# A change to a kernel

A Trainium2 kernel in Tile for eight cores. Each change is traced through the code before it is run; then its result is given, and at the end why.

## The inputs

From the reference program:

~~~python
kernel_name = 'mk_macaron_d2_jaxref_r4_8c5c6d'
~~~

The reference program's inputs, by name, type and shape, before any split over the cores:

~~~text
L0_attn_x: bfloat16 [8, 512, 256]
L0_attn_wq: bfloat16 [256, 256]
L0_attn_wk: bfloat16 [256, 256]
L0_attn_wv: bfloat16 [256, 256]
L0_attn_in_proj_w: bfloat16 [768, 256]
L0_attn_in_proj_b: bfloat16 [768]
L0_attn_out_w: bfloat16 [256, 256]
L0_attn_out_b: bfloat16 [256]
L0_ffn_Wg: bfloat16 [256, 8]
L0_ffn_W1: bfloat16 [8, 256, 1024]
L0_ffn_b1: bfloat16 [8, 1024]
L0_ffn_W2: bfloat16 [8, 1024, 256]
L0_ffn_b2: bfloat16 [8, 256]
L1_attn_w_q: bfloat16 [16, 256, 64]
L1_attn_w_k: bfloat16 [16, 256, 64]
L1_attn_w_v: bfloat16 [16, 256, 64]
L1_attn_w_o: bfloat16 [1024, 256]
L1_ffn_gate_w: bfloat16 [16, 256]
L1_ffn_w1: bfloat16 [16, 256, 128]
L1_ffn_w2: bfloat16 [16, 128, 256]
L1_ffn_w3: bfloat16 [16, 256, 128]
L1_ffn_ws1: bfloat16 [256, 256]
L1_ffn_ws2: bfloat16 [256, 256]
L1_ffn_ws3: bfloat16 [256, 256]
~~~

## The kernel

This version passes the check below.

~~~python
import numpy as np
from concourse import mybir
import concourse.bass as bass
F32 = mybir.dt.float32
F16 = mybir.dt.float16
BF = mybir.dt.bfloat16
ALU = mybir.AluOpType
ACTF = mybir.ActivationFunctionType
AX = mybir.AxisListType
PE = mybir.EngineType.PE
def input_shard_spec():
    return {"L0_attn_x": (("core_a", "core_b", "hbm"), None, None)}
def _tables():
    i = np.arange(128, dtype=np.float32)
    theta = (np.float32(10000.0) ** (np.float32(-2.0) * (i - np.float32(1.0)) / np.float32(256))).astype(np.float32)
    ang = (theta[:, None] * np.arange(512, dtype=np.float32)[None, :]).astype(np.float32)
    cos = np.cos(ang.astype(np.float64)).astype(np.float32)
    sin = np.sin(ang.astype(np.float64)).astype(np.float32)
    r, c = np.arange(64), np.arange(128)
    big = np.float32(-60000.0)
    pA, mA = np.zeros((128, 2, 128), np.float32), np.zeros((128, 2, 128), np.float32)
    for t in range(2):
        seg = c[None, :] - 64 * t == r[:, None]
        pA[0:64, t] = pA[64:128, t] = (seg & (r[:, None] > 0)) | ((c[None, :] >= 64 * (t + 1)) & (r[:, None] == 0))
        mA[0:64, t] = mA[64:128, t] = (seg & (r[:, None] < 63)) | ((c[None, :] < 64 * t) & (r[:, None] == 63))
    pB = np.where((r[:, None] == 0) | (r[:, None] > r[None, :]), big, 0.0).astype(np.float32)
    mB = np.where((r[:, None] == 63) | (r[None, :] > r[:, None]), big, 0.0).astype(np.float32)
    pB, mB = np.concatenate([pB, pB], 0), np.concatenate([mB, mB], 0)
    return cos, sin, np.eye(128, dtype=np.float32), pA.reshape(128, 256), pB, mA.reshape(128, 256), mB
class K:
    def __init__(self, tc, ins, outs):
        self.tc, self.nc, self.ins, self.out = tc, tc.nc, ins, outs[0]
    def load_first(self):
        nc, cp, ins = self.nc, self.cp, self.ins
        x_in = ins["L0_attn_x"]
        xbf = self.xp.tile([128, 4, 256], BF, name="xbf")
        for i in range(4):
            nc.sync.dma_start(out=xbf[:, i, :], in_=x_in[0, i * 128:(i + 1) * 128, :])
        nc.scalar.preload_act_table(ACTF.Gelu)
        cos, sin, eye, pA, pB, mA, mB = _tables()
        c = np.arange(128)
        self.t = {}
        for n, arr in (("eye", eye), ("cos", cos), ("sin", sin), ("pA", pA), ("pB", pB), ("mA", mA), ("mB", mB),
                       ("hm", (c[:, None] // 32 % 2 == np.arange(2)[None, :])), ("msel", (c[:, None, None] % 64 == 32 * np.arange(2)[None, :, None]) & (np.ones((1, 1, 128)) > 0)), ("blk", (c[:, None] // 16 == c[None, :] // 16)), ("sel8", (c[:, None] == 16 * np.arange(8)[None, :]))):
            self.t[n] = nc.inline_tensor(np.ascontiguousarray(arr.astype(np.float32)), name="t_" + n)
        self.idh = cp.tile([128, 128], F16, name="idh")
        self.idb = cp.tile([128, 128], BF, name="idb")
        self.id8 = cp.tile([8, 8], F32, name="id8")
        self.blk = cp.tile([128, 128], BF, name="blk")
        self.sel8 = cp.tile([128, 8], F32, name="sel8")
        nc.gpsimd.dma_start(out=self.idh[:], in_=self.t["eye"][:])
        nc.gpsimd.dma_start(out=self.idb[:], in_=self.t["eye"][:])
        self.wg = cp.tile([128, 2, 8], BF, name="wg")
        nc.scalar.dma_start(out=self.wg[:], in_=ins["L0_ffn_Wg"].rearrange("(k p) e -> p k e", p=128))
        b1n = self.xp.tile([64, 128], BF, name="b1n")
        nc.scalar.dma_start(out=b1n[:], in_=ins["L0_ffn_b1"].rearrange("e (m f) -> (e m) f", f=128))
        nc.scalar.dma_start(out=self.id8[:], in_=self.t["eye"][0:8, 0:8])
        nc.gpsimd.dma_start(out=self.blk[:], in_=self.t["blk"][:])
        nc.scalar.dma_start(out=self.sel8[:], in_=self.t["sel8"][:])
        self.mhalf = cp.tile([128, 4], F32, name="mhalf")
        nc.vector.memset(self.mhalf[:], -0.5)
        self.ones_b = cp.tile([128, 128], BF, name="ones_b")
        nc.vector.memset(self.ones_b[:], 1.0)
        self.ones_f = cp.tile([128, 128], F32, name="ones_f")
        nc.vector.memset(self.ones_f[:], 1.0)
        self.w1 = self.bw.tile([128, 8, 2, 1024], BF, name="w1", tag="w1")
        self.w2 = self.bw.tile([128, 8, 8, 256], BF, name="w2", tag="w2")
        self.b2 = cp.tile([8, 256], BF, name="b2")
        for e in range(8):
            nc.sync.dma_start(out=self.w1[:, e], in_=ins["L0_ffn_W1"][e].rearrange("(k p) f -> p k f", p=128))
        nc.sync.dma_start(out=self.b2[:], in_=ins["L0_ffn_b2"][:, :])
        self.x = cp.tile([128, 4, 256], F32, name="x")
        for i in range(4):
            nc.vector.tensor_copy(self.x[:, i, :], xbf[:, i, :])
        self.b1T = cp.tile([128, 64], F32, name="b1T")
        ps = self.pt.tile([128, 1024], BF, name="psb1", tag="T")
        nc.tensor.transpose(ps[:, 0:64], b1n[:], self.idb[0:64, 0:64])
        nc.vector.tensor_copy(self.b1T[:], ps[:, 0:64])
    def load_dma2(self):
        nc, cp, ins = self.nc, self.cp, self.ins
        self.cos = cp.tile([128, 512], F32, name="cos")
        self.sin = cp.tile([128, 512], F32, name="sin")
        self.pA = cp.tile([128, 2, 128], BF, name="pA")
        self.pB = cp.tile([128, 64], BF, name="pB")
        self.mA = cp.tile([128, 2, 128], BF, name="mA")
        self.mB = cp.tile([128, 64], BF, name="mB")
        nc.sync.dma_start(out=self.cos[:], in_=self.t["cos"][:])
        nc.sync.dma_start(out=self.sin[:], in_=self.t["sin"][:])
        nc.gpsimd.dma_start(out=self.pA[:], in_=self.t["pA"].rearrange("p (s c) -> p s c", s=2))
        nc.gpsimd.dma_start(out=self.pB[:], in_=self.t["pB"][:])
        nc.gpsimd.dma_start(out=self.mA[:], in_=self.t["mA"].rearrange("p (s c) -> p s c", s=2))
        nc.gpsimd.dma_start(out=self.mB[:], in_=self.t["mB"][:])
        self.va = cp.tile([128, 4, 16, 32], F16, name="va")
        nc.vector.memset(self.va[:], 0.0)
        self.hm = cp.tile([128, 2], F32, name="hm")
        nc.gpsimd.dma_start(out=self.hm[:], in_=self.t["hm"][:])
        self.msel = cp.tile([128, 2, 128], F16, name="msel")
        nc.gpsimd.dma_start(out=self.msel[:], in_=self.t["msel"][:])
        self.wn = wn = {}
        for n in ("wq", "wk", "wv"):
            wn[n] = self.sp.tile([128, 2, 256], BF, name="n" + n)
            nc.sync.dma_start(out=wn[n][:], in_=ins["L0_attn_" + n].rearrange("(p two) i -> p two i", two=2))
        self.ipn = self.sp.tile([128, 6, 256], BF, name="ipn")
        nc.sync.dma_start(out=self.ipn[:], in_=ins["L0_attn_in_proj_w"].rearrange("(m p) i -> p m i", p=128))
        self.own = self.sp.tile([128, 2, 256], BF, name="own")
        nc.sync.dma_start(out=self.own[:], in_=ins["L0_attn_out_w"].rearrange("(m p) i -> p m i", p=128))
        self.bb = self.sp.tile([128, 2, 4], BF, name="bb")
        nc.gpsimd.memset(self.bb[:], 0.0)
        for qi in range(2):
            src = ins["L0_attn_in_proj_b"][qi * 256:(qi + 1) * 256].rearrange("(g h d) -> h d g", g=4, h=4)
            for h in range(4):
                nc.sync.dma_start(out=self.bb[h * 32:h * 32 + 16, qi, :], in_=src[h])
        self.vb = cp.tile([1, 256], BF, name="vb")
        nc.sync.dma_start(out=self.vb[:], in_=ins["L0_attn_in_proj_b"][512:768].unsqueeze(0))
        self.ob = cp.tile([1, 256], BF, name="ob")
        nc.sync.dma_start(out=self.ob[:], in_=ins["L0_attn_out_b"][:].unsqueeze(0))
        for e in range(8):
            nc.sync.dma_start(out=self.w2[:, e], in_=ins["L0_ffn_W2"][e].rearrange("(m p) d -> p m d", p=128))
        self.gwn = self.sp.tile([16, 256], BF, name="gwn")
        nc.sync.dma_start(out=self.gwn[:], in_=ins["L1_ffn_gate_w"][:, :])
        c = np.arange(128)
        selL = np.zeros((128, 4, 64), np.float32)
        selB = np.zeros((128, 4, 128), np.float32)
        for s_ in range(4):
            selL[:, s_, s_::4] = 1.0
            selB[s_, s_, 0:64] = 1.0
            selB[64 + s_, s_, 64:128] = 1.0
        tl = nc.inline_tensor(selL.reshape(128, 256), name="t_selL")
        tb = nc.inline_tensor(selB.reshape(128, 512), name="t_selB")
        self.selL = cp.tile([128, 4, 64], BF, name="selL")
        self.selB = cp.tile([128, 4, 128], BF, name="selB")
        nc.gpsimd.dma_start(out=self.selL[:], in_=tl.rearrange("p (s c) -> p s c", s=4))
        nc.gpsimd.dma_start(out=self.selB[:], in_=tb.rearrange("p (s c) -> p s c", s=4))
    def load_ffn1(self):
        nc, ins = self.nc, self.ins
        F = self.bw.tile([128, 16384], BF, name="fw", tag="w1")
        self.f1 = F[:, 0:4096].rearrange("p (e k f) -> p e k f", k=2, f=128)
        self.f3 = F[:, 4096:8192].rearrange("p (e k f) -> p e k f", k=2, f=128)
        self.f2 = F[:, 8192:12288].rearrange("p (e d) -> p e d", d=256)
        self.s1, self.s3, self.s2 = (F[:, 12288 + 512 * i:12800 + 512 * i].rearrange("p (k f) -> p k f", k=2) for i in range(3))
        for t, n in ((self.s1, "ws1"), (self.s3, "ws3"), (self.s2, "ws2")):
            nc.sync.dma_start(out=t, in_=ins["L1_ffn_" + n].rearrange("(k p) f -> p k f", p=128))
        for e4 in range(4):
            sl = slice(4 * e4, 4 * e4 + 4)
            for t, n in ((self.f1, "w1"), (self.f3, "w3")):
                for dk in range(2):
                    nc.sync.dma_start(out=t[:, sl, dk, :], in_=ins["L1_ffn_" + n][sl, dk * 128:(dk + 1) * 128, :].rearrange("e p f -> p e f"))
            nc.sync.dma_start(out=self.f2[:, sl], in_=ins["L1_ffn_w2"][sl].rearrange("e p d -> p e d"))
    def load_attn1(self):
        nc, ins = self.nc, self.ins
        A = self.bw.tile([128, 16384], BF, name="aww", tag="w2")
        self.aw = {}
        for i, n in enumerate(("q", "k", "v")):
            t = A[:, 2048 * i:2048 * (i + 1)].rearrange("p (k h c) -> p k h c", k=2, c=64)
            for dk in range(2):
                nc.sync.dma_start(out=t[:, dk], in_=ins["L1_attn_w_" + n][:, dk * 128:(dk + 1) * 128, :].rearrange("h p c -> p h c"))
            self.aw[n] = t
        self.awo = A[:, 6144:8192].rearrange("p (k d) -> p k d", d=256)
        nc.sync.dma_start(out=self.awo, in_=ins["L1_attn_w_o"].rearrange("(k p) d -> p k d", p=128))
    def prep_attn0(self):
        nc, cp = self.nc, self.cp
        self.wT = {}
        owp = self.sp.tile([128, 2, 16, 32], BF, name="owp")
        nc.vector.memset(owp[:], 0.0)
        nc.gpsimd.tensor_copy(owp[:, :, :, 0:16], self.own.rearrange("p m (h d) -> p m h d", d=16)[:])
        for n in ("wq", "wk", "wv"):
            ps = self.pt.tile([128, 2, 2, 128], BF, name="psw", tag="T")
            for dk in range(2):
                for eo in range(2):
                    nc.tensor.transpose(ps[:, dk, eo, :], self.wn[n][:, eo, dk * 128:(dk + 1) * 128], self.idb[:])
            t = cp.tile([128, 2, 2, 128], BF, name="T" + n)
            nc.vector.tensor_copy(t[:], ps[:])
            self.wT[n] = t
            yield
        for qi, n in enumerate(("q", "k")):
            t = cp.tile([128, 2, 16, 32], BF, name="ip" + n)
            nc.vector.memset(t[:], 0.0)
            ps = self.pt.tile([128, 2, 2, 128], BF, name="psw", tag="T")
            for eo in range(2):
                for m in range(2):
                    nc.tensor.transpose(ps[:, eo, m, :], self.ipn[:, 2 * qi + m, eo::2], self.idb[:])
            nc.vector.tensor_scalar(out=t[:, :, :, 0:16], in0=ps.rearrange("p e m (h d) -> p e (m h) d", d=16)[:],
                                    scalar1=0.25 if n == "q" else 1.0, scalar2=None, op0=ALU.mult)
            self.wT["ip" + n] = t
            yield
        t = cp.tile([128, 2, 256], BF, name="ipv")
        ps = self.pt.tile([128, 2, 2, 128], BF, name="psw", tag="T")
        for eo in range(2):
            for m in range(2):
                nc.tensor.transpose(ps[:, eo, m, :], self.ipn[:, 4 + m, eo::2], self.idb[:])
        nc.vector.tensor_copy(t[:], ps.rearrange("p e m o -> p e (m o)")[:])
        self.wT["ipv"] = t
        yield
        t = cp.tile([128, 4, 256], BF, name="owT")
        ps = self.pt.tile([128, 4, 2, 128], BF, name="psw2", tag="T")
        for g in range(4):
            for m in range(2):
                nc.tensor.transpose(ps[:, g, m, :], owp.rearrange("p m h d -> p m (h d)")[:, m, g * 128:(g + 1) * 128], self.idb[:])
        nc.vector.tensor_copy(t[:], ps.rearrange("p g m o -> p g (m o)")[:])
        self.wT["ow"] = t
        yield
        self.bq = cp.tile([128, 4], F32, name="bq")
        self.bk = cp.tile([128, 4], F32, name="bk")
        nc.vector.tensor_scalar(out=self.bq[:], in0=self.bb[:, 0, :], scalar1=0.25, scalar2=None, op0=ALU.mult)
        nc.vector.tensor_copy(self.bk[:], self.bb[:, 1, :])
        self.gwT = cp.tile([128, 2, 16], BF, name="gwT")
        ps = self.pt.tile([128, 2, 16], BF, name="psg", tag="T")
        for dk in range(2):
            nc.tensor.transpose(ps[:, dk, :], self.gwn[:, dk * 128:(dk + 1) * 128], self.idb[0:16, 0:16])
        nc.vector.tensor_copy(self.gwT[:], ps[:])
    def ln_hl(self, lo=True, keep=False):
        nc, sp = self.nc, self.sp
        xn = sp.tile([128, 4, 256], F32, name="xn", tag="xn")
        xh = sp.tile([128, 4, 256], F16, name="xh", tag="xh")
        xhT = sp.tile([128, 2, 512], F16, name="xhT", tag="xhT")
        st = sp.tile([128, 4, 6], F32, name="st", tag="st")
        mv = sp.tile([128, 4, 2], F32, name="mv", tag="mv")
        ve = sp.tile([128, 4], F32, name="ve", tag="ve")
        rs = sp.tile([128, 4], F32, name="rs", tag="rs")
        nb = sp.tile([128, 4], F32, name="nb", tag="nb")
        if lo:
            xl = sp.tile([128, 4, 256], F16, name="xl", tag="xl")
            xlT = sp.tile([128, 2, 512], F16, name="xlT", tag="xlT")
        for i in range(4):
            h = slice(i, i + 1)
            nc.vector.bn_stats(out=st[:, i, :], in_=self.x[:, i, :])
            nc.vector.bn_aggr(out=mv[:, i, :], in_=st[:, i, :])
            nc.vector.tensor_scalar(out=ve[:, h], in0=mv[:, i, 1:2], scalar1=1e-5, scalar2=None, op0=ALU.add)
            nc.gpsimd.tensor_tensor(out=rs[:, h], in0=ve[:, h], in1=self.mhalf[:, h], op=ALU.pow)
        for i in range(4):
            h = slice(i, i + 1)
            nc.vector.tensor_scalar(out=xh[:, i, :], in0=self.x[:, i, :], scalar1=mv[:, i, 0:1], scalar2=rs[:, h],
                                    op0=ALU.subtract, op1=ALU.mult)
            ps = self.pt.tile([128, 2, 128], F16, name="psxh", tag="T")
            for dk in range(2):
                nc.tensor.transpose(ps[:, dk, :], xh[:, i, dk * 128:(dk + 1) * 128], self.idh[:])
            (nc.scalar.copy if i % 2 == 0 else nc.vector.tensor_copy)(xhT[:, :, i * 128:(i + 1) * 128], ps[:])
            if lo or keep:
                nc.vector.scalar_tensor_tensor(out=nb[:, h], in0=mv[:, i, 0:1], scalar=-1.0, in1=rs[:, h], op0=ALU.mult, op1=ALU.mult)
                nc.scalar.activation(xn[:, i, :], self.x[:, i, :], ACTF.Identity, scale=rs[:, h], bias=nb[:, h])
        if lo:
            for i in range(4):
                nc.vector.tensor_tensor(out=xl[:, i, :], in0=xn[:, i, :], in1=xh[:, i, :], op=ALU.subtract)
                ps = self.pt.tile([128, 2, 128], F16, name="psxl", tag="T")
                for dk in range(2):
                    nc.tensor.transpose(ps[:, dk, :], xl[:, i, dk * 128:(dk + 1) * 128], self.idh[:])
                nc.scalar.copy(xlT[:, :, i * 128:(i + 1) * 128], ps[:])
            return xhT, xlT
        return xn, xhT
    def topk(self, xhT, xlT, res):
        nc, sp, tc = self.nc, self.sp, self.tc
        pk = self.pk
        zl = pk.tile([8, 512], F32, name="zl", tag="K")
        n = 0
        for src in (xhT, xlT):
            for dk in range(2):
                nc.tensor.matmul(zl[:], lhsT=self.wg[:, dk, :], rhs=src[:, dk, :], start=n == 0, stop=n == 3)
                n += 1
        ST = sp.tile([8, 512], F32, name="ST", tag="ST")
        nc.scalar.activation(ST[:], zl[:], ACTF.Tanh, scale=0.5)
        nc.vector.tensor_scalar(out=ST[:], in0=ST[:], scalar1=0.5, scalar2=0.5, op0=ALU.mult, op1=ALU.add)
        Sm = sp.tile([128, 32], F32, name="Sm", tag="Sm")
        nc.scalar.dma_start(out=Sm[:], in_=ST.rearrange("e (c j) -> e c j", j=32)[:])
        ev = self.ev
        with tc.collective(replica_groups=[list(range(8))], shared_outs=[ev[:]], sems=1) as cc:
            (recv,) = cc.sems
            inc = cc.remote_dma_broadcast_einops(ev[:], Sm[:], remote_sem=recv, repeat="R p f -> S p R f")
            cc.wait_inc(recv, inc, acquire=[ev[:]])
        yield
        Sp = pk.tile([128, 4, 8], F32, name="Sp", tag="K")
        for i in range(4):
            nc.tensor.transpose(Sp[:, i, :], ST[:, i * 128:(i + 1) * 128], self.id8[:])
        S = sp.tile([128, 4, 8], F32, name="S", tag="S")
        nc.vector.tensor_copy(S[:], Sp[:])
        thr = sp.tile([128, 1], F32, name="thr", tag="thr")
        nc.vector.memset(thr[:], 0.5)
        evf = ev.rearrange("p r j -> p (r j)")
        yield
        NIT = 24
        for it in range(NIT):
            cmp = sp.tile([128, 256], BF, name="cmp", tag="cmp")
            cn = sp.tile([128, 1], BF, name="cn", tag="cn")
            with nc.allow_low_precision(reason="counts up to 256 are exact"):
                nc.vector.tensor_scalar(out=cmp[:], in0=evf[:], scalar1=thr[:, 0:1], scalar2=None, op0=ALU.is_ge, op1=ALU.add, accum_out=cn[:])
            tot = pk.tile([128, 1], F32, name="tot", tag="K")
            nc.tensor.matmul(tot[:], lhsT=self.blk[:], rhs=cn[:], start=True, stop=True)
            u = sp.tile([128, 1], F32, name="u", tag="u")
            last = it == NIT - 1
            s = 2.0 ** -(it + 2) if not last else 2.0 ** -(it + 1)
            nc.vector.tensor_scalar(out=u[:], in0=tot[:], scalar1=1023.5, scalar2=2.0 * s if not last else s, op0=ALU.is_ge, op1=ALU.mult)
            nc.vector.scalar_tensor_tensor(out=thr[:], in0=u[:], scalar=-s, in1=thr[:], op0=ALU.add, op1=ALU.add)
            yield
        t8 = sp.tile([128, 8], F32, name="t8", tag="t8")
        nc.vector.tensor_scalar(out=t8[:], in0=self.sel8[:], scalar1=thr[:, 0:1], scalar2=None, op0=ALU.mult)
        tb = pk.tile([128, 8], F32, name="tb", tag="K")
        nc.tensor.matmul(tb[:], lhsT=self.ones_f[:], rhs=t8[:], start=True, stop=True)
        tbs = sp.tile([128, 8], F32, name="tbs", tag="tbs")
        nc.vector.tensor_copy(tbs[:], tb[:])
        coef = sp.tile([128, 4, 8], F32, name="coef", tag="coef")
        nc.vector.tensor_tensor(out=coef[:], in0=S[:], in1=tbs.unsqueeze(1).to_broadcast([128, 4, 8]), op=ALU.is_ge)
        nc.vector.scalar_tensor_tensor(out=coef[:], in0=coef[:], scalar=0.5, in1=S[:], op0=ALU.mult, op1=ALU.mult)
        coefh = sp.tile([128, 4, 8], F16, name="coefh", tag="coefh")
        nc.vector.tensor_copy(coefh[:], coef[:])
        yield
        ctp = pk.tile([8, 4, 128], F16, name="ctp", tag="K")
        for i in range(4):
            nc.tensor.transpose(ctp[:, i, :], coefh[:, i, :], self.idh[:])
        cT = sp.tile([8, 4, 128], F16, name="cT", tag="cT")
        nc.vector.tensor_copy(cT[:], ctp[:])
        res["coef"], res["cT"] = coef, cT
        yield
    def ffn0(self, first):
        nc, sp, tc = self.nc, self.sp, self.tc
        with tc.psum_pool(name="pt", bufs=2, reuse_waits="tile") as self.pt, tc.psum_pool(name="pk", bufs=1, reuse_waits="tile") as self.pk, \
                tc.psum_pool(name="ph", bufs=3, reuse_waits="tile") as ph, tc.psum_pool(name="po", bufs=2, reuse_waits="tile") as po:
            if first:
                self.load_first()
            else:
                tc.keep_in_program_order(nc.scalar.preload_act_table(ACTF.Gelu))
            xhT, xlT = self.ln_hl()
            if first:
                self.load_dma2()
            res = {}
            tk = self.topk(xhT, xlT, res)
            hs = []
            blk = 0
            prep = self.prep_attn0() if first else None
            def w2tile(i):
                psb = self.pk.tile([128, 256], F32, name="psb", tag="K")
                nc.tensor.matmul(psb[:], lhsT=res["cT"][:, i, :], rhs=self.b2[:], start=True, stop=True)
                for e in range(8):
                    ps = (po.tile([128, 256], F32, name="pso", tag="O") if e % 2 else ph.tile([128, 256], F32, name="pso", tag="H"))
                    for m in range(8):
                        nc.tensor.matmul(ps[:], lhsT=hs[e][:, m, i * 128:(i + 1) * 128], rhs=self.w2[:, e, m, :], start=m == 0, stop=m == 7)
                    if e == 0:
                        nc.vector.tensor_tensor(out=self.x[:, i, :], in0=psb[:], in1=self.x[:, i, :], op=ALU.add)
                    nc.vector.scalar_tensor_tensor(out=self.x[:, i, :], in0=ps[:], scalar=res["coef"][:, i, e:e + 1], in1=self.x[:, i, :],
                                                   op0=ALU.mult, op1=ALU.add)
            with tc.manual_schedule(engines={PE}):
                for e in range(8):
                    h = self.hp.tile([128, 8, 512], BF, name="h%d" % e)
                    for m in range(8):
                        ps = ph.tile([128, 512], F32, name="psh", tag="H")
                        for dk in range(2):
                            nc.tensor.matmul(ps[:], lhsT=self.w1[:, e, dk, m * 128:(m + 1) * 128], rhs=xhT[:, dk, :], start=dk == 0, stop=dk == 1)
                        nc.scalar.activation(h[:, m, :], ps[:], ACTF.Gelu, bias=self.b1T[:, e * 8 + m:e * 8 + m + 1])
                        blk += 1
                        if blk in (2, 8) or (blk >= 15 and blk % 2):
                            next(tk, None)
                        if first and blk >= 40 and blk % 3 == 0:
                            next(prep, None)
                    hs.append(h)
                for _ in tk:
                    pass
                if first:
                    for _ in prep:
                        pass
                else:
                    self.load_ffn1()
                w2tile(0)
            for i in range(1, 4):
                w2tile(i)
    def attn0(self):
        nc, sp, ap, tc = self.nc, self.sp, self.ap, self.tc
        NLE = "natural_log_exp_and_others"
        with tc.psum_pool(name="pt", bufs=2, reuse_waits="tile") as self.pt, tc.psum_pool(name="pr", bufs=3, reuse_waits="tile") as pr:
            tc.keep_in_program_order(nc.scalar.preload_act_table_set(NLE))
            xhT, xlT = self.ln_hl()
            y = {}
            va = self.va
            with tc.manual_schedule(engines={PE, mybir.EngineType.Pool, mybir.EngineType.Activation}):
                for n in ("wq", "wk"):
                    ps = pr.tile([128, 2, 512], F32, name="psr", tag="R")
                    for eo in range(2):
                        c = 0
                        for src in (xhT, xlT):
                            for dk in range(2):
                                nc.tensor.matmul(ps[:, eo, :], lhsT=self.wT[n][:, dk, eo, :], rhs=src[:, dk, :], start=c == 0, stop=c == 3)
                                c += 1
                    t1 = ap.tile([128, 2, 512], F32, name="t1", tag="t1")
                    t2 = ap.tile([128, 2, 512], F32, name="t2", tag="t2")
                    yh = ap.tile([128, 2, 512], BF, name="yh" + n, tag="yh" + n)
                    yf = ap.tile([128, 2, 512], F32, name="yf", tag="yf" + n)
                    yl = ap.tile([128, 2, 512], BF, name="yl" + n, tag="yl" + n)
                    for eo in range(2):
                        nc.vector.tensor_tensor(out=t1[:, eo, :], in0=ps[:, eo, :], in1=self.cos[:], op=ALU.mult)
                        nc.vector.tensor_tensor(out=t2[:, eo, :], in0=ps[:, 1 - eo, :], in1=self.sin[:], op=ALU.mult)
                        op = ALU.add if eo == 0 else ALU.subtract
                        nc.vector.tensor_tensor(out=yf[:, eo, :], in0=t1[:, eo, :], in1=t2[:, eo, :], op=op)
                        nc.scalar.copy(yh[:, eo, :], yf[:, eo, :])
                        nc.gpsimd.tensor_tensor(out=yl[:, eo, :], in0=yf[:, eo, :], in1=yh[:, eo, :], op=ALU.subtract)
                    y[n] = (yh, yl)
                ps = pr.tile([128, 2, 512], F32, name="psr", tag="R")
                for eo in range(2):
                    for dk in range(2):
                        nc.tensor.matmul(ps[:, eo, :], lhsT=self.wT["wv"][:, dk, eo, :], rhs=xhT[:, dk, :], start=dk == 0, stop=dk == 1)
                vf = ap.tile([128, 2, 512], F32, name="vf", tag="vf")
                v1 = ap.tile([128, 2, 512], F32, name="v1", tag="v1")
                v2 = ap.tile([128, 2, 512], F32, name="v2", tag="v2")
                yv = ap.tile([128, 2, 512], F16, name="yv", tag="yv")
                nc.scalar.copy(vf[:], ps[:])
                for eo in range(2):
                    nc.gpsimd.tensor_tensor(out=v1[:, eo, :], in0=vf[:, eo, :], in1=self.cos[:], op=ALU.mult)
                    nc.gpsimd.tensor_tensor(out=v2[:, eo, :], in0=vf[:, 1 - eo, :], in1=self.sin[:], op=ALU.mult)
                    nc.gpsimd.tensor_tensor(out=yv[:, eo, :], in0=v1[:, eo, :], in1=v2[:, eo, :], op=ALU.add if eo == 0 else ALU.subtract)
            y["wv"] = (yv,)
        with tc.psum_pool(name="pa", bufs=3, reuse_waits="tile") as pa, tc.psum_pool(name="pb2", bufs=1, reuse_waits="tile") as pb:
            T4 = lambda n, dt=F16: ap.tile([128, 4, 512], dt, name=n)
            kh, kl = T4("kh"), T4("kl")
            qh = [T4("qh%d" % x) for x in range(2)]
            ql = [T4("ql%d" % x) for x in range(2)]
            mT = T4("mT")
            oT = T4("oT")
            Ms = [ap.tile([128, 4, 128], F16, name="M%d" % k) for k in range(2)]
            for k in range(2):
                nc.gpsimd.memset(Ms[k][:], 0.0)
            def inproj(g):
                for n, src, bias in (("q", "wq", self.bq), ("k", "wk", self.bk)):
                    w = self.wT["ip" + n].rearrange("p e h d -> p e (h d)")
                    ps = pb.tile([128, 512], F32, name="psq", tag="po" if n == "q" else "pl")
                    c = 0
                    for s in y[src]:
                        for eo in range(2):
                            nc.tensor.matmul(ps[:], lhsT=w[:, eo, g * 128:(g + 1) * 128], rhs=s[:, eo, :], start=c == 0, stop=c == 3)
                            c += 1
                    if n == "k":
                        nc.scalar.activation(kh[:, g, :], ps[:], ACTF.Identity, bias=bias[:, g:g + 1])
                        nc.vector.scalar_tensor_tensor(out=kl[:, g, :], in0=ps[:], scalar=bias[:, g:g + 1], in1=kh[:, g, :], op0=ALU.add, op1=ALU.subtract)
                    else:
                        th = ap.tile([128, 512], F16, name="th", tag="th%d" % (g % 2))
                        tl = ap.tile([128, 512], F16, name="tl", tag="tl%d" % (g % 2))
                        nc.scalar.activation(th[:], ps[:], ACTF.Identity, bias=bias[:, g:g + 1])
                        for x in range(2):
                            nc.vector.tensor_scalar(out=qh[x][:, g, :], in0=th[:], scalar1=self.hm[:, x:x + 1], scalar2=None, op0=ALU.mult)
                        nc.vector.scalar_tensor_tensor(out=tl[:], in0=ps[:], scalar=bias[:, g:g + 1], in1=th[:], op0=ALU.add, op1=ALU.subtract)
                        for x in range(2):
                            nc.gpsimd.tensor_scalar(out=ql[x][:, g, :], in0=tl[:], scalar1=self.hm[:, x:x + 1], scalar2=None, op0=ALU.mult)
            def vproj():
                for i in range(4):
                    ps = pb.tile([128, 256], F32, name="psv", tag=("po", "pl")[i % 2])
                    for eo in range(2):
                        nc.tensor.matmul(ps[:], lhsT=y["wv"][0][:, eo, i * 128:(i + 1) * 128], rhs=self.wT["ipv"][:, eo, :], start=eo == 0, stop=False)
                    nc.tensor.matmul(ps[:], lhsT=self.ones_b[0:1, :], rhs=self.vb[:], start=False, stop=True)
                    nc.vector.tensor_copy(va[:, i, :, 0:16], ps.rearrange("p (h d) -> p h d", d=16)[:])
            def mtile(g, i, x):
                N = (i + 1) * 128
                ps = pa.tile([128, 2, 512], F32, name="psm", tag="A")
                for a in range(2):
                    r = slice(64 * a, 64 * a + 64)
                    nc.tensor.matmul(ps[:, a, 0:N], lhsT=qh[x][r, g, i * 128:(i + 1) * 128], rhs=kh[r, g, 0:N], start=True, stop=True)
                for t in range(2):
                    for a in range(2):
                        r = slice(64 * a, 64 * a + 64)
                        c0 = i * 128 + 64 * t
                        nc.tensor.matmul(ps[:, a, c0:c0 + 64], lhsT=self.mA[r, t, :], rhs=self.mB[r, :], start=False, stop=True, skip_group_check=True)
                c0 = 32 * x
                nc.vector.tensor_reduce(out=Ms[g % 2][:, i, c0:c0 + 65:64], in_=ps[:, :, 0:N], axis=AX.X, op=ALU.max, negate=True)
                if i == 3 and x == 1:
                    pend_end.append([g, 2])
            def maxend(g):
                mt = pa.tile([128, 2, 1024], F16, name="mt", tag="A")
                for i in range(4):
                    nc.tensor.transpose(mt[:, 0, i * 128:(i + 1) * 128], Ms[g % 2][:, i, :], self.idh[:])
                nc.scalar.copy(mT[:, g, :], mt[:, 0, 0:512])
            acc = {}
            def pv(g, kt, Ps):
                q0 = kt * 128
                if kt == 0:
                    acc[g] = (pb.tile([128, 512], F32, name="po", tag="po"), pb.tile([128, 512], F32, name="pl", tag="pl"))
                po, pl = acc[g]
                for t, lh in ((po, None), (pl, self.ones_b[:, 0:32])):
                    for j in range(4):
                        r = slice(32 * j, 32 * j + 32)
                        nc.tensor.matmul(t[r, q0:512], lhsT=va[:, kt, g * 4 + j, :] if lh is None else lh, rhs=Ps[j % 2][:, j // 2, q0:512],
                                         start=kt == 0, stop=kt == 3, tile_position=(0, 32 * j), skip_group_check=True)
                if kt == 3:
                    R = ap.tile([128, 512], F32, name="R", tag="t1")
                    nc.scalar.activation(R[:], pl[:], ACTF.Ln)
                    nc.scalar.activation(R[:], R[:], ACTF.Exp, scale=-1.0)
                    nc.vector.tensor_tensor(out=oT[:, g, :], in0=po[:], in1=R[:], op=ALU.mult)
            def ptile(g, kt, jj):
                q0 = kt * 128
                ps = pa.tile([128, 2, 512], F32, name="pss", tag="A")
                for n, (kt_, qt_) in enumerate(((kh, qh[jj]), (kl, qh[jj]), (kh, ql[jj]), (None, mT))):
                    for a in range(2):
                        r = slice(64 * a, 64 * a + 64)
                        nc.tensor.matmul(ps[:, a, q0:512], lhsT=self.msel[r, jj, :] if kt_ is None else kt_[r, g, q0:q0 + 128], rhs=qt_[r, g, q0:512],
                                         start=n == 0, stop=n == 3)
                for t in range(2):
                    for a in range(2):
                        r = slice(64 * a, 64 * a + 64)
                        c0 = q0 + 64 * t
                        nc.tensor.matmul(ps[:, a, c0:c0 + 64], lhsT=self.pA[r, t, :], rhs=self.pB[r, :], start=False, stop=True, skip_group_check=True)
                P = self.Pp.tile([128, 2, 512], BF, name="P", tag="P")
                nc.scalar.activation(P[:, :, q0:512], ps[:, :, q0:512], ACTF.Exp)
                return P
            pend_end = []
            mlist = [(g, i, jj) for g in range(4) for i in range(4) for jj in range(2)]
            plist = [(g, kt, jj) for g in range(4) for kt in range(4) for jj in range(2)]
            def nextm():
                if mlist:
                    mtile(*mlist.pop(0))
                for e in pend_end:
                    e[1] -= 1
                if pend_end and (pend_end[0][1] <= 0):
                    maxend(pend_end.pop(0)[0])
            with tc.manual_schedule(engines={PE}):
                inproj(0)
                for n in range(12):
                    if n in (3, 6, 9):
                        inproj(n // 3)
                    if n == 10:
                        vproj()
                    nextm()
                prev, cur = None, []
                for n, (g, kt, jj) in enumerate(plist):
                    cur.append(ptile(g, kt, jj))
                    nextm()
                    if jj == 1:
                        if prev is not None:
                            pv(*prev)
                        prev, cur = (g, kt, cur), []
                pv(*prev)
        with tc.psum_pool(name="pz", bufs=2, reuse_waits="tile") as pz:
            for i in range(4):
                ps = pz.tile([128, 256], F32, name="psx", tag="Z")
                for g in range(4):
                    nc.tensor.matmul(ps[:], lhsT=oT[:, g, i * 128:(i + 1) * 128], rhs=self.wT["ow"][:, g, :], start=g == 0, stop=False)
                nc.tensor.matmul(ps[:], lhsT=self.ones_b[0:1, :], rhs=self.ob[:], start=False, stop=True)
                nc.vector.tensor_tensor(out=self.x[:, i, :], in0=ps[:], in1=self.x[:, i, :], op=ALU.add)
    def ffn1(self):
        nc, sp, fp, tc = self.nc, self.sp, self.fp, self.tc
        with tc.psum_pool(name="pt", bufs=2, reuse_waits="tile") as self.pt, tc.psum_pool(name="pf", bufs=2, reuse_waits="tile") as pf, \
                tc.psum_pool(name="py", bufs=1, reuse_waits="tile") as py:
            self.ffn1_body(pf, py)
    def ffn1_body(self, pf, py):
        nc, sp, fp, tc = self.nc, self.sp, self.fp, self.tc
        tc.keep_in_program_order(nc.scalar.preload_act_table(ACTF.Exp))
        _, xT = self.ln_hl(lo=False)
        zl = self.pt.tile([128, 4, 16], F32, name="zl1", tag="T")
        for i in range(4):
            for dk in range(2):
                nc.tensor.matmul(zl[:, i, :], lhsT=xT[:, dk, i * 128:(i + 1) * 128], rhs=self.gwT[:, dk, :], start=dk == 0, stop=dk == 1)
        T = lambda n, sh=[128, 4, 16], dt=F32: sp.tile(sh, dt, name=n, tag=n)
        nm = T("g_nm", [128, 4])
        nc.vector.tensor_reduce(out=nm[:], in_=zl[:], axis=AX.X, op=ALU.max)
        ze = T("g_ze")
        nc.vector.tensor_tensor(out=ze[:], in0=zl[:], in1=nm.unsqueeze(2).to_broadcast([128, 4, 16]), op=ALU.subtract)
        nc.scalar.activation(ze[:], ze[:], ACTF.Exp)
        sm = T("g_sm", [128, 4])
        nc.vector.tensor_reduce(out=sm[:], in_=ze[:], axis=AX.X, op=ALU.add)
        nc.vector.reciprocal(sm[:], sm[:])
        sc = T("g_sc")
        nc.vector.tensor_tensor(out=sc[:], in0=ze[:], in1=sm.unsqueeze(2).to_broadcast([128, 4, 16]), op=ALU.mult)
        gs = T("g_gs", [128, 16])
        nc.vector.tensor_reduce(out=gs[:], in_=sc.rearrange("p i (g k) -> p (i g) k", k=4)[:], axis=AX.X, op=ALU.max)
        g4 = gs.rearrange("p (i g) -> p i g", g=4)
        gr = T("g_gr", [128, 4, 4, 4])
        nc.vector.tensor_tensor(out=gr[:], in0=g4.unsqueeze(2).to_broadcast([128, 4, 4, 4]), in1=g4.unsqueeze(3).to_broadcast([128, 4, 4, 4]), op=ALU.is_gt)
        gc = T("g_gc", [128, 16])
        nc.vector.tensor_reduce(out=gc[:], in_=gr.rearrange("p i a b -> p (i a) b")[:], axis=AX.X, op=ALU.add)
        nc.vector.tensor_scalar(out=gc[:], in0=gc[:], scalar1=1.5, scalar2=None, op0=ALU.is_lt)
        ms = T("g_ms")
        nc.vector.tensor_tensor(out=ms.rearrange("p i (g k) -> p (i g) k", k=4)[:], in0=sc.rearrange("p i (g k) -> p (i g) k", k=4)[:],
                                in1=gc.unsqueeze(2).to_broadcast([128, 16, 4]), op=ALU.mult)
        t8 = T("g_t8", [128, 4, 8])
        for i in range(4):
            nc.vector.max(out=t8[:, i, :], in_=ms[:, i, :])
        mk = T("g_mk")
        nc.vector.tensor_tensor(out=mk[:], in0=ms[:], in1=t8[:, :, 3:4].to_broadcast([128, 4, 16]), op=ALU.is_ge)
        cb = T("g_cb", [128, 4, 16], BF)
        nc.vector.tensor_tensor(out=cb[:], in0=ms[:], in1=mk[:], op=ALU.mult)
        ctp = self.pt.tile([16, 4, 128], BF, name="ctp1", tag="T")
        for i in range(4):
            nc.tensor.transpose(ctp[:, i, :], cb[:, i, :], self.idb[:])
        cT = T("g_cT", [16, 512], BF)
        nc.vector.tensor_copy(cT[:], ctp.rearrange("e i t -> e (i t)")[:])
        cd = self.dp.tile([16, 512], BF, name="cd", tag="cd")
        nc.sync.dma_start(out=cd[:], in_=cT[:])
        cbc = self.cbp.tile([128, 16, 512], BF, name="cbc", tag="cbc")
        for e in range(16):
            nc.sync.dma_start(out=cbc[:, e, :], in_=cd[e:e + 1, :].to_broadcast([128, 512]))
        ypa = py.tile([128, 2, 512], F32, name="ypa", tag="Y")
        order = [("s", 0), ("s", 1)] + [("e", e) for e in range(16)]
        def second(n, a2, w2):
            for i in range(4):
                nc.tensor.matmul(ypa[:, i // 2, (i % 2) * 256:(i % 2) * 256 + 256], lhsT=a2[:, i * 128:(i + 1) * 128], rhs=w2,
                                 start=n == 0 and i % 2 == 0, stop=n == len(order) - 1, skip_group_check=True)
        pend = []
        for n, (kind, e) in enumerate(order):
            p1 = pf.tile([128, 512], F32, name="p1", tag="P1")
            p3 = pf.tile([128, 512], F32, name="p3", tag="P3")
            for dk in range(2):
                w = self.s1[:, dk, e * 128:(e + 1) * 128] if kind == "s" else self.f1[:, e, dk, :]
                nc.tensor.matmul(p1[:], lhsT=w, rhs=xT[:, dk, :], start=dk == 0, stop=dk == 1)
            for dk in range(2):
                w = self.s3[:, dk, e * 128:(e + 1) * 128] if kind == "s" else self.f3[:, e, dk, :]
                nc.tensor.matmul(p3[:], lhsT=w, rhs=xT[:, dk, :], start=dk == 0, stop=dk == 1)
            sg = fp.tile([128, 512], BF, name="sg", tag="sg")
            nc.scalar.activation(sg[:], p1[:], ACTF.Silu)
            a = fp.tile([128, 512], BF, name="a", tag="a")
            nc.vector.tensor_tensor(out=a[:], in0=p3[:], in1=sg[:], op=ALU.mult)
            if kind == "e":
                a2 = fp.tile([128, 512], BF, name="a2", tag="a2")
                (nc.gpsimd if e % 4 else nc.vector).tensor_tensor(out=a2[:], in0=a[:], in1=cbc[:, e, :], op=ALU.mult)
                pend.append((n, a2, self.f2[:, e, :]))
            else:
                pend.append((n, a, self.s2[:, e, :]))
            if len(pend) > 4:
                second(*pend.pop(0))
        for p in pend:
            second(*p)
        nc.vector.scalar_tensor_tensor(out=self.x.rearrange("p (a b) d -> p a (b d)", a=2)[:], in0=ypa[:], scalar=0.5,
                                       in1=self.x.rearrange("p (a b) d -> p a (b d)", a=2)[:], op0=ALU.mult, op1=ALU.add)
    def attn1(self):
        nc, sp, ap, tc = self.nc, self.sp, self.ap, self.tc
        with tc.psum_pool(name="pt", bufs=2, reuse_waits="tile") as self.pt, tc.psum_pool(name="pq", bufs=4, reuse_waits="tile") as pq:
            tc.keep_in_program_order(nc.scalar.preload_act_table(ACTF.Exp))
            xn, xT = self.ln_hl(lo=False, keep=True)
            nc.gpsimd.tensor_tensor(out=self.x[:], in0=self.x[:], in1=xn[:], op=ALU.add)
            qk = {n: ap.tile([128, 8, 512], BF, name="a1" + n, tag="a1" + n) for n in ("q", "k")}
            for m in range(8):
                for n in ("q", "k"):
                    w = self.aw[n].rearrange("p k h c -> p k (h c)")
                    ps = pq.tile([128, 512], F32, name="psq1", tag="Q")
                    for dk in range(2):
                        nc.tensor.matmul(ps[:], lhsT=w[:, dk, m * 128:(m + 1) * 128], rhs=xT[:, dk, :], start=dk == 0, stop=dk == 1)
                    (nc.vector.tensor_copy if n == "q" else nc.scalar.copy)(qk[n][:, m, :], ps[:])
            v = ap.tile([128, 4, 1024], BF, name="a1v", tag="a1v")
            w = self.aw["v"].rearrange("p k h c -> p k (h c)")
            for c in range(2):
                for i in range(4):
                    ps = pq.tile([128, 512], F32, name="psv1", tag="Q")
                    for dk in range(2):
                        nc.tensor.matmul(ps[:], lhsT=xT[:, dk, i * 128:(i + 1) * 128], rhs=w[:, dk, c * 512:(c + 1) * 512], start=dk == 0, stop=dk == 1)
                    nc.vector.tensor_copy(v[:, i, c * 512:(c + 1) * 512], ps[:])
        zT = ap.tile([128, 8, 512], BF, name="zT", tag="zT")
        zu = zT
        with tc.psum_pool(name="pa", bufs=2, reuse_waits="tile") as pa, tc.psum_pool(name="pb", bufs=1, reuse_waits="tile") as pb, \
                tc.psum_pool(name="pz", bufs=2, reuse_waits="tile") as pz:
            pls = [pb.tile([128, 512], F32, name="pl%d" % hf, tag="pl%d" % hf) for hf in range(2)]
            pos = {}
            def pv(hp, kt, P):
                if kt == 0:
                    pos[hp] = pz.tile([128, 512], F32, name="po1", tag="po")
                for t in (0, 1):
                    for j in range(2):
                        r = slice(64 * j, 64 * j + 64)
                        h = hp * 2 + j
                        if t == 0:
                            nc.tensor.matmul(pos[hp][r, :], lhsT=v[:, kt, h * 64:(h + 1) * 64], rhs=P[:, j, :], start=kt == 0, stop=kt == 3,
                                             tile_position=(0, 64 * j), skip_group_check=True)
                        else:
                            nc.tensor.matmul(pls[hp // 4][r, :], lhsT=self.selL[:, hp % 4, :], rhs=P[:, j, :], start=kt == 0 and hp % 4 == 0,
                                             stop=kt == 3 and hp % 4 == 3, tile_position=(0, 64 * j), skip_group_check=True)
                if kt == 3:
                    nc.vector.tensor_copy(zu[:, hp, :], pos[hp][:])
            def norm(hf):
                R = ap.tile([128, 512], F32, name="R", tag="R")
                nc.vector.reciprocal(R[:], pls[hf][:])
                Rb = ap.tile([128, 512], BF, name="Rb", tag="Rb")
                nc.vector.tensor_copy(Rb[:], R[:])
                for s4 in range(4):
                    hp = hf * 4 + s4
                    ps = pz.tile([128, 512], F32, name="prb", tag="po")
                    nc.tensor.matmul(ps[:], lhsT=self.selB[:, s4, :], rhs=Rb[:], start=True, stop=True)
                    nc.vector.tensor_tensor(out=zT[:, hp, :], in0=ps[:], in1=zu[:, hp, :], op=ALU.mult)
            prev = None
            for hp in range(8):
                for kt in range(4):
                    ps = pa.tile([128, 2, 512], F32, name="pss1", tag="A")
                    for j in range(2):
                        r = slice(64 * j, 64 * j + 64)
                        nc.tensor.matmul(ps[:, j, :], lhsT=qk["k"][r, hp, kt * 128:(kt + 1) * 128], rhs=qk["q"][r, hp, :], start=True, stop=True)
                    P = self.Pp.tile([128, 2, 512], BF, name="P", tag="P")
                    nc.scalar.activation(P[:], ps[:], ACTF.Exp, scale=0.125)
                    if prev is not None:
                        pv(*prev)
                        if prev[0] == 4 and prev[1] == 1:
                            norm(0)
                    prev = (hp, kt, P)
            pv(*prev)
            norm(1)
        with tc.psum_pool(name="pz2", bufs=2, reuse_waits="tile") as pz:
            for i in range(4):
                ps = pz.tile([128, 256], F32, name="psz", tag="Z")
                for m in range(8):
                    nc.tensor.matmul(ps[:], lhsT=zT[:, m, i * 128:(i + 1) * 128], rhs=self.awo[:, m, :], start=m == 0, stop=m == 7)
                nc.vector.tensor_tensor(out=self.x[:, i, :], in0=ps[:], in1=self.x[:, i, :], op=ALU.add)
    def run(self):
        tc, nc = self.tc, self.nc
        with tc.sbuf_pool(name="cp", bufs=1) as self.cp, tc.sbuf_pool(name="sp", bufs=1) as self.sp, \
                tc.tile_pool(name="dp", bufs=1, space=bass.MemoryType.DRAM) as self.dp:
            self.ev = self.cp.tile([128, 8, 32], F32, name="ev")
            with tc.sbuf_pool(name="bw", bufs=1, reuse_waits="tile") as self.bw:
                self.layers()
    def layers(self):
            tc, nc = self.tc, self.nc
            if True:
                with tc.sbuf_pool(name="hp", bufs=1) as self.hp, tc.sbuf_pool(name="xp", bufs=1) as self.xp:
                    self.ffn0(True)
                with tc.sbuf_pool(name="ap0", bufs=1, reuse_waits="tile") as self.ap, tc.sbuf_pool(name="Pp0", bufs=4, reuse_waits="tile") as self.Pp:
                    self.attn0()
            with tc.sbuf_pool(name="hp2", bufs=1, reuse_waits="tile") as self.hp:
                self.ffn0(False)
            with tc.sbuf_pool(name="cb", bufs=1, reuse_waits="tile") as self.cbp, tc.sbuf_pool(name="fp", bufs=6, reuse_waits="tile") as self.fp:
                self.ffn1()
                self.load_attn1()
            with tc.sbuf_pool(name="ap1", bufs=1, reuse_waits="tile") as self.ap, tc.sbuf_pool(name="Pp1", bufs=3, reuse_waits="tile") as self.Pp:
                self.attn1()
            with tc.sbuf_pool(name="cb2", bufs=1, reuse_waits="tile") as self.cbp, tc.sbuf_pool(name="fp2", bufs=6, reuse_waits="tile") as self.fp:
                self.ffn1()
            with tc.sbuf_pool(name="og", bufs=1) as op:
                xo = op.tile([128, 1024], BF, name="xo")
                nc.vector.tensor_copy(xo[:], self.x.rearrange("p i d -> p (i d)")[:])
                every = op.tile([128, 8, 1024], BF, name="every")
                with tc.collective(replica_groups=[list(range(8))], shared_outs=[every[:]], sems=1) as cc:
                    (recv,) = cc.sems
                    inc = cc.remote_dma_broadcast_einops(every[:], xo[:], remote_sem=recv, repeat="R p f -> S p R f")
                    cc.wait_inc(recv, inc, acquire=[every[:]])
                for r in range(8):
                    nc.sync.dma_start(out=self.out[r].rearrange("(i p) d -> p i d", p=128), in_=every[:, r, :].rearrange("p (i d) -> p i d", d=256))
def kernel(tc, ins, outs):
    K(tc, ins, outs).run()
~~~

## The check

Each version is built for the chip and then run in the instruction-level simulator with its race detector on. The run must end, and the outputs must be finite and agree with the reference within bounds. A version can fail by a data race, a semaphore race, a deadlock, NaN or inf, wrong values, a read of memory that it has not written, or a refusal by the build. The simulator fills memory that was never written with NaN and refuses most reads of bytes that still belong to an earlier tile. Tile gives a tile its slot at its first write; tiles of one tag take their slots in the order in which the code first writes them, while other ready work may be reordered; a deadlock over slots is found when the kernel is built.

## Change 1, to the kernel above

~~~diff
--- before.py
+++ after.py
@@ -41,7 +41,7 @@
         c = np.arange(128)
         self.t = {}
         for n, arr in (("eye", eye), ("cos", cos), ("sin", sin), ("pA", pA), ("pB", pB), ("mA", mA), ("mB", mB),
-                       ("hm", (c[:, None] // 32 % 2 == np.arange(2)[None, :])), ("msel", (c[:, None, None] % 64 == 32 * np.arange(2)[None, :, None]) & (np.ones((1, 1, 128)) > 0)), ("blk", (c[:, None] // 16 == c[None, :] // 16)), ("sel8", (c[:, None] == 16 * np.arange(8)[None, :]))):
+                       ("krow", (c[:, None] % 32 == 16)), ("hm", (c[:, None] // 32 % 2 == np.arange(2)[None, :])), ("blk", (c[:, None] // 16 == c[None, :] // 16)), ("sel8", (c[:, None] == 16 * np.arange(8)[None, :]))):
             self.t[n] = nc.inline_tensor(np.ascontiguousarray(arr.astype(np.float32)), name="t_" + n)
         self.idh = cp.tile([128, 128], F16, name="idh")
         self.idb = cp.tile([128, 128], BF, name="idb")
@@ -94,8 +94,8 @@
         nc.vector.memset(self.va[:], 0.0)
         self.hm = cp.tile([128, 2], F32, name="hm")
         nc.gpsimd.dma_start(out=self.hm[:], in_=self.t["hm"][:])
-        self.msel = cp.tile([128, 2, 128], F16, name="msel")
-        nc.gpsimd.dma_start(out=self.msel[:], in_=self.t["msel"][:])
+        self.krow = cp.tile([128, 1], F32, name="krow")
+        nc.gpsimd.dma_start(out=self.krow[:], in_=self.t["krow"][:])
         self.wn = wn = {}
         for n in ("wq", "wk", "wv"):
             wn[n] = self.sp.tile([128, 2, 256], BF, name="n" + n)
@@ -202,7 +202,7 @@
         self.bq = cp.tile([128, 4], F32, name="bq")
         self.bk = cp.tile([128, 4], F32, name="bk")
         nc.vector.tensor_scalar(out=self.bq[:], in0=self.bb[:, 0, :], scalar1=0.25, scalar2=None, op0=ALU.mult)
-        nc.vector.tensor_copy(self.bk[:], self.bb[:, 1, :])
+        nc.vector.tensor_scalar(out=self.bk[:], in0=self.bb[:, 1, :], scalar1=self.krow[:, 0:1], scalar2=None, op0=ALU.add)
         self.gwT = cp.tile([128, 2, 16], BF, name="gwT")
         ps = self.pt.tile([128, 2, 16], BF, name="psg", tag="T")
         for dk in range(2):
@@ -409,7 +409,6 @@
             kh, kl = T4("kh"), T4("kl")
             qh = [T4("qh%d" % x) for x in range(2)]
             ql = [T4("ql%d" % x) for x in range(2)]
-            mT = T4("mT")
             oT = T4("oT")
             Ms = [ap.tile([128, 4, 128], F16, name="M%d" % k) for k in range(2)]
             for k in range(2):
@@ -434,7 +433,7 @@
                             nc.vector.tensor_scalar(out=qh[x][:, g, :], in0=th[:], scalar1=self.hm[:, x:x + 1], scalar2=None, op0=ALU.mult)
                         nc.vector.scalar_tensor_tensor(out=tl[:], in0=ps[:], scalar=bias[:, g:g + 1], in1=th[:], op0=ALU.add, op1=ALU.subtract)
                         for x in range(2):
-                            nc.gpsimd.tensor_scalar(out=ql[x][:, g, :], in0=tl[:], scalar1=self.hm[:, x:x + 1], scalar2=None, op0=ALU.mult)
+                            nc.vector.tensor_scalar(out=ql[x][:, g, :], in0=tl[:], scalar1=self.hm[:, x:x + 1], scalar2=None, op0=ALU.mult)
             def vproj():
                 for i in range(4):
                     ps = pb.tile([128, 256], F32, name="psv", tag=("po", "pl")[i % 2])
@@ -461,7 +460,8 @@
                 mt = pa.tile([128, 2, 1024], F16, name="mt", tag="A")
                 for i in range(4):
                     nc.tensor.transpose(mt[:, 0, i * 128:(i + 1) * 128], Ms[g % 2][:, i, :], self.idh[:])
-                nc.scalar.copy(mT[:, g, :], mt[:, 0, 0:512])
+                for x in range(2):
+                    nc.vector.scalar_tensor_tensor(out=ql[x][:, g, :], in0=mt[:, 0, 0:512], scalar=self.hm[:, x:x + 1], in1=ql[x][:, g, :], op0=ALU.mult, op1=ALU.add)
             acc = {}
             def pv(g, kt, Ps):
                 q0 = kt * 128
@@ -481,11 +481,11 @@
             def ptile(g, kt, jj):
                 q0 = kt * 128
                 ps = pa.tile([128, 2, 512], F32, name="pss", tag="A")
-                for n, (kt_, qt_) in enumerate(((kh, qh[jj]), (kl, qh[jj]), (kh, ql[jj]), (None, mT))):
+                for n, (kt_, qt_) in enumerate(((kh, qh[jj]), (kl, qh[jj]), (kh, ql[jj]))):
                     for a in range(2):
                         r = slice(64 * a, 64 * a + 64)
-                        nc.tensor.matmul(ps[:, a, q0:512], lhsT=self.msel[r, jj, :] if kt_ is None else kt_[r, g, q0:q0 + 128], rhs=qt_[r, g, q0:512],
-                                         start=n == 0, stop=n == 3)
+                        nc.tensor.matmul(ps[:, a, q0:512], lhsT=kt_[r, g, q0:q0 + 128], rhs=qt_[r, g, q0:512],
+                                         start=n == 0, stop=n == 2)
                 for t in range(2):
                     for a in range(2):
                         r = slice(64 * a, 64 * a + 64)
@@ -506,10 +506,10 @@
                     maxend(pend_end.pop(0)[0])
             with tc.manual_schedule(engines={PE}):
                 inproj(0)
-                for n in range(12):
-                    if n in (3, 6, 9):
-                        inproj(n // 3)
-                    if n == 10:
+                for n in range(10):
+                    if n in (2, 4, 6):
+                        inproj(n // 2)
+                    if n == 8:
                         vproj()
                     nextm()
                 prev, cur = None, []
~~~

### Trace

1. The hunks, in order.
 - Tables: `msel` leaves `self.t`; `krow` enters, a [128, 1] array with 1.0 where `c % 32 == 16`.
 - `load_dma2`: the `msel` tile (F16, [128, 2, 128]) becomes `krow` (F32, [128, 1]), loaded by a gpsimd DMA.
 - `prep_attn0`: `self.bk` becomes `bb[:, 1, :] + krow` in place of a copy.
 - `attn0`: tile `mT` is removed.
 - `inproj`: the `ql` write moves from gpsimd to vector.
 - `maxend`: the scalar copy into `mT` becomes two vector `scalar_tensor_tensor` instructions that add `mt * hm[x]` into `ql[x][:, g, :]`.
 - `ptile`: the fourth operand pair `(None, mT)` goes; `stop` moves to `n == 2`.
 - Prologue: 10 trips instead of 12, `inproj` at 2, 4, 6, `vproj` at 8.

2. `krow` first. The inline table is built in `load_first` as float32, [128, 1]. The DMA has the same dtype on both sides. Its reader is `scalar1=self.krow[:, 0:1]` in `prep_attn0`, which `ffn0(True)` advances only from `blk >= 40`, after `load_dma2` has been issued, and the tile dependency orders it. No read of `msel` remains, since `ptile` loses its only one. Writer and reader agree in name.

3. What does `bk` hold? `bb` is memset to 0.0 and then filled on partitions `h * 32 : h * 32 + 16` only, so partitions 16, 48, 80 and 112 are zero before the addition and 1.0 after it. The weight tile `ipk` is memset to zero with only `[..., 0:16]` written, so the projection of row 16 of each head is 0. `kh` at those rows is therefore 0 + 1 = 1, and `kl` is (0 + 1) - 1 = 0. A constant-one row exists at partitions 16, 48, 80 and 112.

4. Does that one disturb the max pass? `mtile` multiplies `qh[x]` with `kh`. `qh` at row 16 is zero: the query weights are padded the same way and `bq` is 0 there. The product contributes 0, so the maxima in `Ms` are unchanged.

5. Are the new vector operands legal? `in0=mt[:, 0, 0:512]` is F16 in PSUM, `in1` and `out` are F16 in SBUF, and the scalar is a [P, 1] F32 in SBUF. Only one tensor comes from PSUM, which the Trainium skill's PSUM page allows. `out` equals `in1` exactly, element for element, and all start at partition 0. The moved `ql` write has one SBUF tensor and a pointer scalar at partition 0. Legal on both counts.

6. Is `maxend(g)` traced before `ptile(g)`? Prologue trips 0 to 7 take the eight `mtile` calls of g = 0. At trip 7 `pend_end` gains [0, 2] and the same `nextm` lowers it to 1; trip 8 lowers it to 0 and calls `maxend(0)`. The first `ptile` follows after trip 9. For g = 1, the last `mtile` is list index 15, reached at main-loop n = 5; `maxend(1)` falls at n = 6, and `ptile(1, 0, 0)` is n = 8. For g = 3, index 31 is at n = 21, `maxend(3)` at n = 22, `ptile(3, 0, 0)` at n = 24. Each in-place update of `ql` also follows its `inproj(g)`: `inproj(1)` at trip 2, `inproj(3)` at trip 6. The order holds with two trips fewer.

7. Slots: `inproj` and `vproj` still take tags `po` and `pl` with one slot each and release them after evacuation; `pv(0, 0)` first writes `acc` after `vproj` at trip 8. Pool `pa` rotates three slots of two banks, and `mt` at 2 × 1024 × 2 = 4096 bytes fits one. `Ms[0]` is rewritten by g = 2 from index 16, after `maxend(0)`. Space only shrinks. No cycle appears here.

8. In which rows does the max land? `mtile` is not in the diff: `c0 = 32 * x` and `out=Ms[g % 2][:, i, c0:c0 + 65:64]`. For x = 0 the columns are 0 and 64; for x = 1 they are 32 and 96. After the transpose in `maxend` the negated maxima are on partitions 0, 64, 32 and 96 of `mt`, and all other partitions are zero from the `Ms` memset. `hm[x]` is 1 where `c // 32 % 2 == x`, so `ql[0]` gains -max at partitions 0 and 64, and `ql[1]` at 32 and 96.

9. Does the constant-one row meet those rows? The `kh` × `ql` product pairs equal partitions. Row 0 of `kh` is the first real key dimension, `k[0]` with its bias, not 1. The ones are on row 16, where `ql` holds 0 + 0. The old `msel` had its ones at `c % 64 == 32 * jj`, partitions 0, 64, 32 and 96, matching `Ms`; the new table is 16 partitions off. The score in `ptile` thus becomes s - max · k[0] rather than s - max, with k[0] differing per key.

10. Does softmax cancel this? A per-query constant would cancel in `po` over `pl`; max · k[0] varies by key and does not. The attention weights are wrong for every head on every schedule.

11. Finite or not? `Exp` now runs without the protecting shift. The magnitudes of the inputs are in unprinted lines. The code suggests large scores: attn0 carries high and low F16 halves of q and k and a max pass, while `attn1` omits both. With a max in the hundreds, a negative k[0] drives `Exp` past the F32 range and gives inf in `P`; then `Ln` of inf and `Exp` of -inf give 0, and `po * R` is inf · 0 = NaN. A positive k[0] for all admitted keys gives `pl` = 0, and `Ln(0)` leads to 0 · inf. With modest scores the result would be finite and wrong.

12. Weighing: order, slots and legality close. The mismatch of row 16 against row 0 is certain on every schedule, so the version is forecast to fail numerically. The unshifted exponent, amplified by max · k[0], makes overflow to inf or NaN the more likely first sign, with finite wrong values the alternative.

Verdict before the run: it produces NaN or inf (chance of passing: 3 in 100).

### Result

The version produced NaN or inf.

~~~text
concourse.bass_interp.WorkerFailure: Worker process crashed during simulation: 1 (exit code 1), 2 (exit code 1), 3 (exit code 1), 4 (exit code 1), 5 (exit code 1), 6 (exit code 1), 7 (exit code 1), 8 (exit code 1)
Worker 1 raised bass_rust.NonfiniteError: dt.float32@pss_1569_set:[[1024, 128], [1, 1024]]_acted has 51742 nonfinite elements, 39.47601318359375%
(The other workers' errors are in this exception's `raised`, and on stderr.)
~~~

## Trying a fix

Step 9 found it. Its unshifted score fills `pss`, where the message counts 51742 nonfinite elements of 128 × 1024 (39.476%), likely in the `Exp` of step 11. The maxima must land on partitions 16, 80, 48, 112; shifting `c0` keeps real key rows untouched, which moving `krow` would not.

~~~diff
--- before.py
+++ after.py
@@ -453,5 +453,5 @@
                         c0 = i * 128 + 64 * t
                         nc.tensor.matmul(ps[:, a, c0:c0 + 64], lhsT=self.mA[r, t, :], rhs=self.mB[r, :], start=False, stop=True, skip_group_check=True)
-                c0 = 32 * x
+                c0 = 32 * x + 16
                 nc.vector.tensor_reduce(out=Ms[g % 2][:, i, c0:c0 + 65:64], in_=ps[:, :, 0:N], axis=AX.X, op=ALU.max, negate=True)
                 if i == 3 and x == 1:
~~~

Columns 16 and 80 for x = 0, 48 and 112 for x = 1, become the partitions where `kh` is 1 and `hm[x]` is 1; `qh`, `kl` and the old `ql` are 0 there, so the product adds exactly -max. The last column, 112, stays inside 128. Counts and space do not change. The remaining risk is a fault hidden by the crash, in the shortened prologue or the in-place `ql` update, which steps 6 and 7 support. Chance of passing: 92 in 100.

The patched version passed the check.

The run confirms that moving the maxima 16 partitions up cures the fault with one line; the patched version was not run on a chip. It adds no order and keeps the whole change, the shorter prologue and in-place `ql` update included, giving up nothing. It passed together with those hunks, so none of them is proven alone, and no other printed line needs the same mend.

## Why change 1 failed

The rule is the contraction in the printed code: a matmul multiplies equal partitions of its two operands, so a value carried in a spare row is added unscaled only where the other operand holds one in that row.

In the passing kernel, `msel` had its ones at `c % 64 == 32 * jj`, the very rows where `Ms` put the maxima.

On a chip (not run) the same lines compute the same wrong scores, so the output would be harmed, not only the checker offended.

The trace in hindsight. The forecast was right, and by the true cause; steps 3, 8 and 9 decided it and hold. Step 11 overstates both branches. A negative k[0] drives `Exp` past the F32 range only for a key whose s - max · k[0] exceeds about 88, which a small k[0] or a very negative s can prevent even with a max in the hundreds. A positive k[0] for all admitted keys gives `pl` = 0 only where max · k[0] exceeds every admitted s by enough to underflow `Exp`; a key with s near a large max and k[0] below 1 can still have a large positive exponent. The recounts agree: `maxend(0)` at trip 8, `maxend(1)` at n = 6, `maxend(3)` at n = 22, ahead of n = 24. Step 11 rested on input magnitudes in unprinted lines. The result settles that nonfinite values arise, and likely at the `Exp` output, before the `Ln` and `po * R` chain that the step follows further. The patched version passed with the order and slots that steps 6 and 7 recounted.

To carry over. When a bias or shift is folded into a matmul through a spare contraction row, check that the constant-one row on one operand and the value row on the other sit on the same partition, including in the writer that the diff leaves untouched.
